# A change to a kernel

A Trainium2 kernel in Tile for eight cores. Each change is traced through the code before it is run; then its result is given, and at the end why.

## The inputs

From the reference program:

~~~python
kernel_name = 'mk_adaln_ffn_d2_seqx_r8_b6a31a'
~~~

The reference program's inputs, by name, type and shape, before any split over the cores:

~~~text
x: bfloat16 [8, 128, 128]
cond_1024: bfloat16 [8, 128]
L0_cond_Wx: bfloat16 [128, 128]
L0_cond_Wh: bfloat16 [128, 128]
L0_cond_b: bfloat16 [128]
L0_ffn_Wg: bfloat16 [16, 128]
L0_ffn_W1: bfloat16 [16, 128, 128]
L0_ffn_b1: bfloat16 [16, 128]
L0_ffn_W2: bfloat16 [16, 128, 128]
L0_ffn_b2: bfloat16 [16, 128]
L0_ffn_W3: bfloat16 [16, 128, 128]
L0_ffn_b3: bfloat16 [16, 128]
L1_cond_weight: bfloat16 [128, 128]
L1_ffn_W1: bfloat16 [512, 128]
L1_ffn_b1: bfloat16 [512]
L1_ffn_W2: bfloat16 [128, 512]
L1_ffn_b2: bfloat16 [128]
~~~

## The kernel

This version passes the check below.

~~~python
import concourse.bass as bass
import concourse.tile as tile
from concourse import mybir
from concourse.masks import make_identity
BF = mybir.dt.bfloat16
F16 = mybir.dt.float16
F32 = mybir.dt.float32
I16 = mybir.dt.int16
I32 = mybir.dt.int32
ACTF = mybir.ActivationFunctionType
ALU = mybir.AluOpType
AX = mybir.AxisListType
ET = mybir.EngineType
T = 128
D = 128
E = 16
H = 512
NCH = 4
CW = T // NCH
NA = 5
NP = 15
NI = 12
KL = NP + NI
KM = 21
TOL_LAST = 2.0 ** -12
TOL_MOE = 2.0 ** -9
def input_shard_spec():
    allc = ("core_a", "core_b", "hbm")
    return {"x": (allc, None, None), "cond_1024": (allc, None)}
def kernel(tc, ins, outs):
    nc = tc.nc
    sb = tc.tile_pool(name="sb", bufs=1)
    ps = tc.tile_pool(name="ps", bufs=1, space=bass.MemoryType.PSUM)
    with sb as sb, ps as ps:
        with tc.manual_schedule(engines={ET.PE, ET.Activation, ET.DVE, ET.SP, ET.Pool}):
            Kernel(tc, nc, ins, outs[0], sb, ps).run()
class Kernel:
    def __init__(self, tc, nc, ins, out, sb, ps):
        self.tc, self.nc, self.ins, self.out, self.sb, self.ps = tc, nc, ins, out, sb, ps
        self.bg = []
        self.npe = 0
        self.fbank = None
        self.credit = dict(PE=0.0, ACT=0.0, DVE=0.0)
    def bank(self, i, shape, dt, name):
        return self.ps.tile(shape, dt, tag=f"b{i}", name=name)
    def t(self, shape, dt, name):
        return self.sb.tile(shape, dt, name=name, tag=name.rstrip("_"))
    def add(self, eng, cost, fn):
        self.bg.append((eng, cost, fn))
    def gap(self, n):
        self.bg.extend([("GAP", 0, None)] * n)
    def slot(self, pe=0.0, act=0.0, dve=0.0):
        c = self.credit
        for e, v in (("PE", pe), ("ACT", act), ("DVE", dve)):
            c[e] = min(c[e] + v, 250.0 if e != "PE" else 110.0)
        while self.bg:
            eng, cost, fn = self.bg[0]
            if eng == "GAP":
                self.bg.pop(0)
                return
            if eng != "POOL":
                if c[eng] <= 0:
                    return
                c[eng] -= cost
            self.bg.pop(0)
            self.npe += eng == "PE"
            fn()
    def fill(self, q, n=128):
        if self.fbank is not None:
            self.nc.tensor.matmul(self.fbank[:, 0:n], lhsT=self.ident[:], rhs=self.onesb[:, 0:n], start=True, stop=True)
            return
        self.nc.tensor.matmul(self.B[q][:, 0:4, :], lhsT=self.onesb[:], rhs=self.zer[:].rearrange("p (a b) -> p a b", b=CW), start=False, stop=True, skip_group_check=True)
    def flush(self):
        while self.bg:
            eng, cost, fn = self.bg.pop(0)
            if fn is not None:
                fn()
    def run(self):
        nc = self.nc
        self.loads()
        self.recur()
        self.check()
        self.moe(True)
        self.tail(True)
        with self.tc.If(self.okv < 2 * D):
            self.redo()
        self.gather()
    def loads(self):
        nc, ins, t = self.nc, self.ins, self.t
        sync, act, gp = nc.sync, nc.scalar, nc.gpsimd
        self.xn = t([T, D], BF, "xn")
        sync.dma_start(out=self.xn[:], in_=ins["x"][0])
        self.brow = t([1, D], BF, "brow")
        act.dma_start(out=self.brow[:], in_=ins["L0_cond_b"].rearrange("(o d) -> o d", o=1))
        self.wx = t([D, D], BF, "wx")
        sync.dma_start(out=self.wx[:], in_=ins["L0_cond_Wx"][:, :])
        self.wh = t([D, D], BF, "wh")
        act.dma_start(out=self.wh[:], in_=ins["L0_cond_Wh"][:, :])
        act.preload_act_table_set("silu_and_others")
        self.ident = t([128, 128], BF, "ident")
        make_identity(nc, self.ident[:])
        self.condc = t([D, 1], BF, "condc")
        gp.dma_start(out=self.condc[:], in_=ins["cond_1024"].rearrange("o d -> d o"))
        self.zer = t([128, 128], BF, "zer")
        nc.vector.memset(self.zer[:], 0.0)
        self.ones1 = t([1, 128], BF, "ones1")
        nc.vector.memset(self.ones1[:], 1.0)
        self.hb = [t([D, T + 1], F16, f"hb{i}") for i in range(2)]
        self.dl = [t([D, T + 1], F16, f"dl{i}") for i in range(4)]
        for a in self.hb + self.dl:
            nc.vector.memset(a[:, 0:1], 0.0)
        self.onesb = t([128, 128], BF, "onesb")
        nc.vector.memset(self.onesb[:], 1.0)
        self.g12 = t([T, 12], F32, "g12")
        gp.memset(self.g12[:], 1e30)
        self.m20 = t([T, 20], F32, "m20")
        gp.memset(self.m20[:], 1e30)
        self.gg = t([T, H + 2], F32, "gg")
        gp.memset(self.gg[:, H:H + 2], 1e-5)
        self.v1T = t([128, H], BF, "v1T")
        sync.dma_start_transpose(out=self.v1T[:], in_=ins["L1_ffn_W1"][:, :])
        self.cw = t([D, D], BF, "cw")
        gp.dma_start(out=self.cw[:], in_=ins["L1_cond_weight"][:, :])
        self.v2n = t([D, H], BF, "v2n")
        gp.dma_start(out=self.v2n[:], in_=ins["L1_ffn_W2"][:, :])
        self.b1n = t([128, 128], BF, "b1n")
        gp.memset(self.b1n[:], 0.0)
        gp.dma_start(out=self.b1n[0:E, :], in_=ins["L0_ffn_b1"][:, :])
        self.b3n = t([128, 128], BF, "b3n")
        gp.memset(self.b3n[:], 0.0)
        gp.dma_start(out=self.b3n[0:E, :], in_=ins["L0_ffn_b3"][:, :])
        self.b2n = t([E, 128], BF, "b2n")
        gp.dma_start(out=self.b2n[:], in_=ins["L0_ffn_b2"][:, :])
        self.c1b = t([128, H], BF, "c1b")
        gp.dma_start(out=self.c1b[:], in_=ins["L1_ffn_b1"].rearrange("(o h) -> o h", o=1).broadcast_to([128, H]))
        self.c2b = t([128, D], BF, "c2b")
        gp.dma_start(out=self.c2b[:], in_=ins["L1_ffn_b2"].rearrange("(o h) -> o h", o=1).broadcast_to([128, D]))
        self.w1T = t([128, E, 128], BF, "w1T")
        self.w3T = t([128, E, 128], BF, "w3T")
        self.w2T = t([128, E, 128], BF, "w2T")
        self.wgT = t([D, E], BF, "wgT")
        for dst, nm in ((self.w1T, "L0_ffn_W1"), (self.w3T, "L0_ffn_W3"), (self.w2T, "L0_ffn_W2")):
            sync.dma_start_transpose(out=dst[:].rearrange("p e b -> p (e b)"), in_=ins[nm].rearrange("e a b -> (e a) b"))
        sync.dma_start_transpose(out=self.wgT[:], in_=ins["L0_ffn_Wg"][:, :])
    def recur(self):
        nc, t, bank = self.nc, self.t, self.bank
        wx, wh = self.wx, self.wh
        self.xT = xT = t([D, T], BF, "xT")
        whn = t([D, D], BF, "whn")
        NB = NP - NA + 2
        NS = NA - 1
        B = self.B = [bank(4 + q, [D, 16, CW], F32, f"jb{q}") for q in range(NCH)]
        for q in range(NCH):
            nc.tensor.matmul(B[q][:], lhsT=self.zer[:], rhs=self.zer[:, 0:CW].unsqueeze(1).broadcast_to([128, 16, CW]), start=True, stop=True)
        xTp = bank(0, [D, T], BF, "xTp")
        nc.tensor.transpose(out=xTp[:], in_=self.xn[:], identity=self.ident[:])
        nc.vector.tensor_copy(out=xT[:], in_=xTp[:])
        xw = B[3][:, 12:16, :].rearrange("p a b -> p (a b)")
        A = [bank(q, [D, NS, CW], F32, f"ja{q}") for q in range(NCH)]
        nc.tensor.matmul(xw, lhsT=self.brow[:], rhs=self.ones1[:], start=False, stop=True, skip_group_check=True)
        for q in (1, 2, 3, 0):
            nc.tensor.matmul(A[q][:], lhsT=self.brow[:], rhs=self.ones1[:, 0:NS * CW], start=True, stop=False)
        nc.tensor.matmul(xw, lhsT=wx[:], rhs=xT[:], start=False, stop=True, skip_group_check=True)
        for q in range(NCH):
            rhs = xT[:, q * CW:(q + 1) * CW].unsqueeze(1).broadcast_to([D, NS, CW])
            nc.tensor.matmul(A[q][:], lhsT=wx[:], rhs=rhs, start=False, stop=True)
        nc.tensor.matmul(A[0][:, :, 0], lhsT=wh[:], rhs=self.condc[:].broadcast_to([D, NS]), start=False, stop=True, skip_group_check=True)
        for q in range(NCH):
            nc.scalar.activation(out=self.hb[1][:, q * CW + 1:(q + 1) * CW + 1], in_=xw[:, q * CW:(q + 1) * CW], func=ACTF.Tanh)
        for q in range(NCH):
            nc.vector.tensor_copy(out=B[q][:, 0:NB, :], in_=xw[:, q * CW:(q + 1) * CW].unsqueeze(1).broadcast_to([D, NB, CW]))
        nc.vector.tensor_scalar(out=whn[:], in0=wh[:], scalar1=-1.0, scalar2=None, op0=ALU.mult)
        self.prep()
        hb, dl = self.hb, self.dl
        for k in range(2, NP + 1):
            if k == NA + 1:
                self.fbank = bank(3, [128, 128], F32, "fbank")
            src, dst = hb[(k - 1) % 2], hb[k % 2]
            for q in range(NCH):
                pt, s = (A[q], k - 2) if k <= NA else (B[q], k - 1 - NA)
                if k == NA + 1 and q == 0:
                    nc.tensor.matmul(B[0][:, 0:NB, 0], lhsT=wh[:], rhs=self.condc[:].broadcast_to([D, NB]), start=False, stop=True, skip_group_check=True)
                if k > 1:
                    nc.tensor.matmul(pt[:, s, :], lhsT=wh[:], rhs=src[:, q * CW:(q + 1) * CW], start=False, stop=True, skip_group_check=True)
                nc.scalar.activation(out=dst[:, q * CW + 1:(q + 1) * CW + 1], in_=pt[:, s, :], func=ACTF.Tanh)
                if k > NA:
                    n = self.npe
                    self.slot(pe=90, act=35, dve=119)
                    if self.npe == n:
                        self.fill(q, 96)
        H0 = hb[NP % 2]
        self.H0 = H0
        self.hm = t([D, T], F16, "hm")
        t32 = [[t([D, CW], F32, f"t32_{i}{q}") for q in range(NCH)] for i in range(2)]
        self.experts(True)
        for k in range(NP + 1, KL + 1):
            j = k - NP - 1
            for q in range(NCH):
                z = B[q][:, NB - 2 + j % 2, :]
                if j < 2:
                    nc.tensor.matmul(z, lhsT=wh[:], rhs=H0[:, q * CW:(q + 1) * CW], start=False, stop=True, skip_group_check=True)
                elif j > 2:
                    nc.tensor.matmul(z, lhsT=whn[:], rhs=dl[(k - 3) % 4][:, q * CW:(q + 1) * CW], start=False, stop=True, skip_group_check=True)
                if j > 0:
                    nc.tensor.matmul(z, lhsT=wh[:], rhs=dl[(k - 1) % 4][:, q * CW:(q + 1) * CW], start=False, stop=True, skip_group_check=True)
                tt = t32[k % 2][q]
                nc.scalar.activation(out=tt[:], in_=z, func=ACTF.Tanh)
                nc.vector.tensor_tensor(out=dl[k % 4][:, q * CW + 1:(q + 1) * CW + 1], in0=tt[:], in1=H0[:, q * CW + 1:(q + 1) * CW + 1], op=ALU.subtract)
                if k == KM and q == NCH - 1:
                    nc.gpsimd.tensor_tensor(out=self.hm[:], in0=H0[:, 1:T + 1], in1=dl[k % 4][:, 1:T + 1], op=ALU.add)
                    self.gap(7)
                    self.experts(False)
                if j >= 1:
                    n = self.npe
                    self.slot(pe=120, act=85, dve=70)
                    if self.npe == n:
                        self.fill((q + 1) % NCH)
        self.dK, self.dP = dl[KL % 4], dl[(KL - 1) % 4]
    def check(self):
        gp, t = self.nc.gpsimd, self.t
        H0, dK = self.H0[:, 1:T + 1], self.dK[:, 1:T + 1]
        c1 = t([D, T], F32, "c1")
        c2 = t([D, T], F32, "c2")
        self.ok = t([D, 2, T], BF, "ok")
        gp.tensor_tensor(out=c1[:], in0=dK, in1=self.dP[:, 1:T + 1], op=ALU.subtract)
        gp.tensor_tensor(out=c2[:], in0=self.hm[:], in1=H0, op=ALU.subtract)
        gp.tensor_tensor(out=c2[:], in0=c2[:], in1=dK, op=ALU.subtract)
        for i, (c, tol) in enumerate(((c1, TOL_LAST), (c2, TOL_MOE))):
            gp.tensor_tensor(out=c[:], in0=c[:], in1=c[:], op=ALU.mult)
            gp.tensor_scalar(out=self.ok[:, i, :], in0=c[:], scalar1=tol * tol, scalar2=None, op0=ALU.is_le)
    def redo(self):
        nc, t, bank = self.nc, self.t, self.bank
        H0, dK = self.H0, self.dK
        f32 = t([D, T], F32, "f32")
        def base():
            z = bank(0, [D, T], F32, "zf")
            nc.tensor.matmul(z[:], lhsT=self.brow[:], rhs=self.ones1[:], start=True, stop=False)
            nc.tensor.matmul(z[:], lhsT=self.wx[:], rhs=self.xT[:], start=False, stop=False)
            nc.tensor.matmul(z[:], lhsT=self.wh[:], rhs=H0[:, 0:T], start=False, stop=True)
            nc.tensor.matmul(z[:, 0:1], lhsT=self.wh[:], rhs=self.condc[:], start=False, stop=True, skip_group_check=True)
            return z
        with self.tc.For_i(0, T):
            z = base()
            nc.scalar.activation(out=H0[:, 1:T + 1], in_=z[:], func=ACTF.Tanh)
        nc.vector.memset(dK[:], 0.0)
        with self.tc.For_i(0, T):
            z = base()
            nc.tensor.matmul(z[:], lhsT=self.wh[:], rhs=dK[:, 0:T], start=False, stop=True, skip_group_check=True)
            nc.scalar.activation(out=f32[:], in_=z[:], func=ACTF.Tanh)
            nc.vector.tensor_tensor(out=dK[:, 1:T + 1], in0=f32[:], in1=H0[:, 1:T + 1], op=ALU.subtract)
        nc.vector.tensor_tensor(out=self.hm[:], in0=H0[:, 1:T + 1], in1=dK[:, 1:T + 1], op=ALU.add)
        self.moe(False)
        self.tail(False)
    def prep(self):
        nc, t, bank = self.nc, self.t, self.bank
        scale = 1.0 / (128.0 ** 0.5)
        ys = t([D, 1], F32, "ys")
        pr = t([D, D], F32, "pr")
        prs = t([D, D], BF, "prs")
        self.cwm = t([D, D], BF, "cwm")
        nc.gpsimd.tensor_scalar(out=ys[:], in0=self.condc[:], scalar1=scale, scalar2=None, op0=ALU.mult)
        nc.gpsimd.tensor_scalar(out=pr[:], in0=self.cw[:], scalar1=ys[:], scalar2=None, op0=ALU.mult)
        nc.gpsimd.tensor_tensor(out=prs[:], in0=pr[:], in1=pr[:], op=ALU.mult)
        dps = [None, None]
        dc = t([D, 1], F32, "dc")
        dp = t([D, 1], F32, "dp")
        mh = t([D, 1], F32, "mh")
        nc.gpsimd.memset(mh[:], -0.5)
        dh = t([D, 1], BF, "dh")
        dhf = t([D, 1], F32, "dhf")
        dlo = t([D, 1], F32, "dlo")
        dgh = t([D, D], BF, "dgh")
        dgl = t([D, D], BF, "dgl")
        def dmm():
            dps[0] = bank(0, [D, 1], F32, "dps")
            nc.tensor.matmul(dps[0][:], lhsT=prs[:], rhs=self.onesb[:, 0:1], start=True, stop=True)
        def dbc():
            dps[1] = bank(0, [D, D], F32, "dpb")
            nc.tensor.matmul(dps[1][:], lhsT=self.onesb[:], rhs=dgh[:], start=True, stop=False)
        def dbc2():
            nc.tensor.matmul(dps[1][:], lhsT=self.onesb[:], rhs=dgl[:], start=False, stop=True)
        def dpow():
            nc.vector.tensor_scalar(out=dc[:], in0=dps[0][:], scalar1=1e-8, scalar2=None, op0=ALU.add)
            nc.gpsimd.tensor_tensor(out=dp[:], in0=dc[:], in1=mh[:], op=ALU.pow)
            nc.gpsimd.tensor_copy(out=dh[:], in_=dp[:])
            nc.gpsimd.tensor_copy(out=dhf[:], in_=dh[:])
            nc.gpsimd.tensor_tensor(out=dlo[:], in0=dp[:], in1=dhf[:], op=ALU.subtract)
            nc.gpsimd.tensor_scalar(out=dgh[:], in0=self.ident[:], scalar1=dhf[:], scalar2=None, op0=ALU.mult)
            nc.gpsimd.tensor_scalar(out=dgl[:], in0=self.ident[:], scalar1=dlo[:], scalar2=None, op0=ALU.mult)
        v = nc.vector
        srcs = (self.v1T[:], self.v2n[:])
        asum = t([128, 2], F32, "asum")
        hl = t([128, 4], BF, "hl")
        tmp = t([128, 2], F32, "tmp")
        self.ws = t([128, 2], F32, "ws")
        rw = t([128, 2], F32, "rw")
        wi = t([128, 2, H], I16, "wi")
        mp = [None]
        for i in range(2):
            self.add("DVE", 600, lambda i=i: v.tensor_reduce(out=asum[:, i:i + 1], in_=srcs[i], axis=AX.X, op=ALU.add, apply_absolute_value=True))
        self.add("DVE", 70, lambda: v.tensor_copy(out=hl[:, 0:2], in_=asum[:]))
        self.add("DVE", 70, lambda: v.tensor_tensor(out=hl[:, 2:4], in0=asum[:], in1=hl[:, 0:2], op=ALU.subtract))
        self.gap(7)
        def mm():
            mp[0] = bank(1, [128, 4], F32, "mp")
            nc.tensor.matmul(mp[0][:], lhsT=self.onesb[:], rhs=hl[:], start=True, stop=True)
        self.add("PE", 30, mm)
        self.add("PE", 30, dmm)
        self.gap(2)
        self.add("DVE", 70, lambda: v.tensor_reduce(out=tmp[:], in_=mp[0][:].rearrange("p (a b) -> p b a", b=2), axis=AX.X, op=ALU.add))
        self.add("DVE", 70, lambda: v.tensor_scalar(out=self.ws[:], in0=tmp[:], scalar1=1.0 / 65536.0, scalar2=1e-5, op0=ALU.mult, op1=ALU.max))
        self.add("DVE", 70, lambda: v.reciprocal(out=rw[:], in_=self.ws[:]))
        self.add("DVE", 70, dpow)
        for i in (1, 0):
            self.add("DVE", 200, lambda i=i: v.tensor_scalar(out=wi[:, i, 0:256], in0=srcs[i][:, 0:256], scalar1=rw[:, i:i + 1], scalar2=None, op0=ALU.mult))
            self.add("DVE", 200, lambda i=i: v.tensor_scalar(out=wi[:, i, 256:512], in0=srcs[i][:, 256:512], scalar1=rw[:, i:i + 1], scalar2=None, op0=ALU.mult))
            for h in range(2):
                self.add("DVE", 135, lambda i=i, h=h: v.tensor_scalar(out=srcs[i][:, h * 256:h * 256 + 256], in0=wi[:, i, h * 256:h * 256 + 256], scalar1=1.0, scalar2=-1.0, op0=ALU.min, op1=ALU.max))
        self.v2T = t([128, 4, D], BF, "v2T")
        vp = [None]
        for r in range(4):
            def tr(r=r):
                if r == 0:
                    vp[0] = bank(1, [128, 4, D], BF, "v2p")
                nc.tensor.transpose(out=vp[0][:, r, :], in_=self.v2n[:, r * 128:(r + 1) * 128], identity=self.ident[:])
            self.add("PE", 107, tr)
        for r in range(2):
            self.add("DVE", 200, lambda r=r: v.tensor_copy(out=self.v2T[:, 2 * r:2 * r + 2, :], in_=vp[0][:, 2 * r:2 * r + 2, :]))
        self.gap(10)
        self.add("PE", 107, dbc)
        self.add("PE", 107, dbc2)
        self.gap(3)
        self.add("DVE", 260, lambda: v.scalar_tensor_tensor(out=self.cwm[:], in0=dps[1][:], scalar=ys[:], in1=self.cw[:], op0=ALU.mult, op1=ALU.mult))
    def up(self, g, bk):
        nc = self.nc
        u = [None, None]
        self.u[g] = u
        pres, mms = [], []
        for i, (bn, w) in enumerate(((self.b1n, self.w1T), (self.b3n, self.w3T))):
            for j in range(4):
                def pre(i=i, j=j, bn=bn):
                    if j == 0:
                        if bk[i] == 3:
                            self.fbank = None
                        u[i] = self.bank(bk[i], [128, 4, T], F32, f"u{i}_{g}")
                    nc.tensor.matmul(u[i][:, j, :], lhsT=bn[:], rhs=self.ident[:, 4 * g + j:4 * g + j + 1].broadcast_to([128, T]), start=(j == 0), stop=True, skip_group_check=True)
                pres.append(pre)
                def mm(i=i, j=j, w=w):
                    nc.tensor.matmul(u[i][:, j, :], lhsT=w[:, 4 * g + j, :], rhs=self.hm[:], start=False, stop=True, skip_group_check=True)
                mms.append(mm)
        return pres, mms
    def experts(self, first):
        if first:
            self.u = [None] * 4
            self.mm01 = []
            for g in range(2):
                pres, mms = self.up(g, (2 * g, 2 * g + 1))
                self.mm01 += mms
                for f in pres:
                    self.add("PE", 75, f)
        else:
            for f in self.mm01:
                self.add("PE", 75, f)
    def moe(self, first):
        nc, t, bank = self.nc, self.t, self.bank
        v, a = nc.vector, nc.scalar
        g12, m20 = self.g12, self.m20
        if first:
            self.flush()
        else:
            for g in range(2):
                for fs in self.up(g, (2 * g, 2 * g + 1)):
                    for f in fs:
                        f()
        scp = bank(6, [T, E], F32, "scp")
        nc.tensor.matmul(scp[:], lhsT=self.H0[:, 1:T + 1], rhs=self.wgT[:], start=True, stop=False)
        nc.tensor.matmul(scp[:], lhsT=self.dK[:, 1:T + 1], rhs=self.wgT[:], start=False, stop=True)
        a1 = [t([128, 4, T], BF, f"a1_{g}") for g in range(4)]
        a2 = [t([128, 4, T], BF, f"a2_{g}") for g in range(4)]
        y = [None] * 4
        ident = self.ident
        def silu(g):
            a.activation(out=a1[g][:], in_=self.u[g][0][:], func=ACTF.Silu)
        def mul(g, j, n=1):
            v.tensor_tensor(out=a2[g][:, j:j + n, :], in0=self.u[g][1][:, j:j + n, :], in1=a1[g][:, j:j + n, :], op=ALU.mult)
        def down(g, bk):
            y[g] = bank(bk, [T, 4, D], F32, f"y_{g}")
            for j in range(4):
                nc.tensor.matmul(y[g][:, j, :], lhsT=a2[g][:, j, :], rhs=self.w2T[:, 4 * g + j, :], start=(j == 0), stop=True, skip_group_check=True)
        silu(0)
        p2, m2 = self.up(2, (4, 5))
        p3, m3 = self.up(3, (7, 6))
        for f in p2[:4] + m2[:4] + p2[4:] + m2[4:] + p3[:4] + m3[:4]:
            f()
        v.tensor_reduce(out=g12[:, 0:4], in_=scp[:].rearrange("p (g k) -> p g k", k=4), axis=AX.X, op=ALU.max)
        xg = t([T, E], F32, "xg")
        v.tensor_scalar(out=xg[:], in0=scp[:], scalar1=1e-20, scalar2=None, op0=ALU.add)
        sg = t([T, E], F32, "sg")
        a.activation(out=sg[:], in_=xg[:], func=ACTF.Silu)
        silu(1)
        g8 = t([T, 8], F32, "g8")
        v.max(out=g8[:], in_=g12[:, 0:10])
        rx = t([T, E], F32, "rx")
        v.reciprocal(out=rx[:], in_=xg[:])
        gr = t([T, 10], F32, "gr")
        v.match_replace(out=gr[:], in_to_replace=g8[:], in_values=g12[:, 0:10], imm_value=2e30)
        mul(0, 0)
        v.scalar_tensor_tensor(out=m20[:, 0:16].rearrange("p (g k) -> p g k", k=4), in0=gr[:, 0:4].unsqueeze(2).broadcast_to([T, 4, 4]), scalar=1e30,
                               in1=scp[:].rearrange("p (g k) -> p g k", k=4), op0=ALU.subtract, op1=ALU.min)
        for f in p3[4:] + m3[4:]:
            f()
        s = t([T, E], F32, "s")
        v.tensor_tensor(out=s[:], in0=sg[:], in1=rx[:], op=ALU.mult)
        mul(0, 1)
        m8 = t([T, 8], F32, "m8")
        v.max(out=m8[:], in_=m20[:])
        mul(0, 2, 2)
        down(0, 0)
        silu(2)
        silu(3)
        mr = t([T, 20], F32, "mr")
        v.match_replace(out=mr[:], in_to_replace=m8[:], in_values=m20[:], imm_value=2e30)
        mul(1, 0)
        wsel = t([T, E], F32, "wsel")
        wsum = t([T, 1], F32, "wsum")
        v.scalar_tensor_tensor(out=wsel[:], in0=mr[:, 0:16], scalar=1.5e30, in1=s[:], op0=ALU.is_ge, op1=ALU.mult, accum_out=wsum[:])
        mul(1, 1)
        wrs = t([T, 1], F32, "wrs")
        v.reciprocal(out=wrs[:], in_=wsum[:])
        mul(1, 2)
        wgt = t([T, E], F32, "wgt")
        v.tensor_scalar(out=wgt[:], in0=wsel[:], scalar1=wrs[:], scalar2=2.5, op0=ALU.mult, op1=ALU.mult)
        wgb = t([T, E], BF, "wgb")
        v.tensor_copy(out=wgb[:], in_=wgt[:])
        ysb = t([T, E, D], BF, "ysb")
        def ev_act(e):
            a.activation(out=ysb[:, e, :], in_=y[e // 4][:, e % 4, :], func=ACTF.Copy, scale=wgt[:, e:e + 1])
        def ev_dve(e, n):
            g, j = e // 4, e % 4
            v.tensor_tensor(out=ysb[:, e:e + n, :], in0=y[g][:, j:j + n, :], in1=wgt[:, e:e + n].unsqueeze(2).broadcast_to([T, n, D]), op=ALU.mult)
        def acc(es, last=False):
            for e in es:
                nc.tensor.matmul(x1a[:], lhsT=ysb[:, e, :], rhs=ident[:], start=False, stop=last and e == es[-1])
        wTp = bank(1, [E, T], BF, "wTp")
        nc.tensor.transpose(out=wTp[:], in_=wgb[:], identity=ident[:])
        wT = t([E, T], BF, "wT")
        for e in range(3):
            ev_act(e)
        a.copy(out=wT[:], in_=wTp[:])
        ev_act(3)
        mul(1, 3)
        down(1, 2)
        x1a = bank(3, [D, T], F32, "x1a")
        nc.tensor.matmul(x1a[:], lhsT=self.xn[:], rhs=ident[:], start=True, stop=False)
        mul(2, 0, 4)
        down(2, 4)
        mul(3, 0, 4)
        down(3, 7)
        nc.tensor.matmul(x1a[:], lhsT=self.b2n[:], rhs=wT[:], start=False, stop=False)
        acc((0, 1, 2, 3))
        ev_dve(4, 4)
        for e in (12, 13, 14, 15):
            ev_act(e)
        acc((4, 5, 6, 7))
        ev_dve(8, 4)
        acc((12, 13, 8, 9, 10, 11, 14, 15), last=True)
        a.preload_act_table_set("gelu_and_others")
        z = self.z = bank(0, [T, D + 1], F32, "z")
        v.memset(z[:, D:D + 1], 1e-5)
        self.x1T = t([D, T], BF, "x1T")
        v.tensor_copy(out=self.x1T[:], in_=x1a[:])
    def tail(self, first):
        nc, t, bank = self.nc, self.t, self.bank
        v = nc.vector
        x1T, ident, gg, z = self.x1T, self.ident, self.gg, self.z
        fb = bank(2, [128, 128], F32, "fb")
        def fill(n):
            for _ in range(n):
                nc.tensor.matmul(fb[:], lhsT=ident[:], rhs=self.onesb[:], start=True, stop=True)
        nc.tensor.matmul(z[:, 0:D], lhsT=x1T[:], rhs=self.cwm[:], start=True, stop=True)
        if first:
            cnt = bank(4, [1, T], F32, "cnt")
            for i in range(2):
                nc.tensor.matmul(cnt[:], lhsT=self.onesb[:, 0:1], rhs=self.ok[:, i, :], start=(i == 0), stop=(i == 1))
            self.flag = t([1, 1], I32, "flag")
        x1p = bank(1, [T, D], F32, "x1q")
        nc.tensor.matmul(x1p[:], lhsT=x1T[:], rhs=ident[:], start=True, stop=True)
        fill(10)
        am1 = t([T, 1], F32, "am1")
        v.tensor_reduce(out=am1[:], in_=z[:], axis=AX.X, op=ALU.max, apply_absolute_value=True)
        r1 = t([T, 1], F32, "r1")
        v.reciprocal(out=r1[:], in_=am1[:])
        if first:
            v.tensor_reduce(out=self.flag[:], in_=cnt[:], axis=AX.X, op=ALU.min)
        al = t([T, 1], F32, "al")
        v.scalar_tensor_tensor(out=al[:], in0=am1[:], scalar=1.0 / 127.0, in1=self.ws[:, 0:1], op0=ALU.mult, op1=ALU.mult)
        zi = t([T, D], I16, "zi")
        v.tensor_scalar(out=zi[:], in0=z[:, 0:D], scalar1=r1[:], scalar2=127.0, op0=ALU.mult, op1=ALU.mult)
        xb = t([T, D], F32, "xb")
        v.tensor_tensor(out=xb[:], in0=x1p[:], in1=self.c2b[:], op=ALU.add)
        zT_ps = bank(5, [D, T], BF, "zT_ps")
        nc.tensor.transpose(out=zT_ps[:], in_=zi[:].bitcast(BF), identity=ident[:])
        fill(4)
        zqT = t([D, T], BF, "zqT")
        v.tensor_scalar(out=zqT[:], in0=zT_ps[:].bitcast(I16), scalar1=-128.0, scalar2=127.0, op0=ALU.max, op1=ALU.min)
        hh = t([T, H], F32, "hh")
        hps = []
        cut = 200
        cuts = ((0, cut), (cut, H))
        for i, (c0, c1) in enumerate(cuts):
            hp = bank(3 + i, [T, c1 - c0], F32, f"hp{i}")
            nc.tensor.matmul(hp[:], lhsT=zqT[:], rhs=self.v1T[:, c0:c1], start=True, stop=True)
            hps.append(hp)
        fill(22)
        for i, (c0, c1) in enumerate(cuts):
            v.scalar_tensor_tensor(out=hh[:, c0:c1], in0=hps[i][:], scalar=al[:], in1=self.c1b[:, c0:c1], op0=ALU.mult, op1=ALU.add)
            nc.scalar.activation(out=gg[:, c0:c1], in_=hh[:, c0:c1], func=ACTF.Gelu)
        v.tensor_reduce(out=gg[:, H:H + 1], in_=gg[:, 0:cut], axis=AX.X, op=ALU.max, apply_absolute_value=True)
        am2 = t([T, 1], F32, "am2")
        v.tensor_reduce(out=am2[:], in_=gg[:, cut:H + 2], axis=AX.X, op=ALU.max, apply_absolute_value=True)
        r2 = t([T, 1], F32, "r2")
        v.reciprocal(out=r2[:], in_=am2[:])
        be = t([T, 1], F32, "be")
        v.scalar_tensor_tensor(out=be[:], in0=am2[:], scalar=1.0 / 127.0, in1=self.ws[:, 1:2], op0=ALU.mult, op1=ALU.mult)
        gi = t([T, 4, 128], I16, "gi")
        gqT = t([128, 4, T], BF, "gqT")
        op_ = bank(5, [T, D], F32, "op")
        gT = [bank(6, [128, 2, T], BF, "gT0"), bank(7, [128, 2, T], BF, "gT1")]
        for i in range(2):
            v.tensor_scalar(out=gi[:, 2 * i:2 * i + 2, :].rearrange("p a b -> p (a b)"), in0=gg[:, 256 * i:256 * i + 256], scalar1=r2[:], scalar2=127.0, op0=ALU.mult, op1=ALU.mult)
            for r in range(2):
                nc.tensor.transpose(out=gT[i][:, r, :], in_=gi[:, 2 * i + r, :].bitcast(BF), identity=ident[:])
        for i in range(2):
            v.tensor_scalar(out=gqT[:, 2 * i:2 * i + 2, :], in0=gT[i][:].bitcast(I16), scalar1=-128.0, scalar2=127.0, op0=ALU.max, op1=ALU.min)
            for r in (2 * i, 2 * i + 1):
                nc.tensor.matmul(op_[:], lhsT=gqT[:, r, :], rhs=self.v2T[:, r, :], start=(r == 0), stop=(r == 3))
        if first:
            self.okv = nc.values_load(self.flag[0:1, 0:1], min_val=0, max_val=2 * D)
            self.mine = t([T, D], BF, "mine")
        v.scalar_tensor_tensor(out=self.mine[:], in0=op_[:], scalar=be[:], in1=xb[:], op0=ALU.mult, op1=ALU.add)
    def gather(self):
        nc, tc, t = self.nc, self.tc, self.t
        every = t([T, 8, D], BF, "every")
        with tc.collective(replica_groups=[list(range(8))], shared_outs=[every[:]], sems=1) as cc:
            (recv,) = cc.sems
            inc = cc.remote_dma_broadcast_einops(every[:], self.mine[:], remote_sem=recv, repeat="R (a b) f -> S (R a) b f", sizes=dict(b=8))
            cc.wait_inc(recv, inc, acquire=[every[:]])
        nc.sync.dma_start(out=self.out.rearrange("r (a b) f -> (r a) b f", b=8), in_=every[:])
~~~

## The check

Each version is built for the chip and then run in the instruction-level simulator with its race detector on. The run must end, and the outputs must be finite and agree with the reference within bounds. A version can fail by a data race, a semaphore race, a deadlock, NaN or inf, wrong values, a read of memory that it has not written, or a refusal by the build. The simulator fills memory that was never written with NaN and refuses most reads of bytes that still belong to an earlier tile. Tile gives a tile its slot at its first write; tiles of one tag take their slots in the order in which the code first writes them, while other ready work may be reordered; a deadlock over slots is found when the kernel is built. The race detector takes semaphore waits and drains, with what follows from them, as order. Queue order serves between TensorE's matmuls and transposes, except in the row-tile case below; on another engine it does not order a compute instruction's write after an earlier compute instruction's read, whatever the distance. It also counts as data races, when nothing orders them, two engines on one PSUM bank and 32-partition quadrant, reads included; two matmuls from different row tiles of one tiling mode into one bank and quadrant; and two Pool instructions in which different Q7 cores both read or both write the same 16 partitions, the cores being counted from each operand's start partition. A wait on an engine's compute instruction covers its earlier compute instructions. Most reads of SBUF or PSUM bytes last written under another tensor's name are refused, padding included.

## Change 1, to the kernel above

~~~diff
--- before.py
+++ after.py
@@ -1,6 +1,8 @@
 import concourse.bass as bass
 import concourse.tile as tile
 from concourse import mybir
+from concourse.kernels.custom_comms.operand import get_peer_info
+from concourse.libnrt import PhysicalAddress, logical_to_physical_core_id
 from concourse.masks import make_identity
 BF = mybir.dt.bfloat16
 F16 = mybir.dt.float16
@@ -539,10 +541,17 @@
             self.mine = t([T, D], BF, "mine")
         v.scalar_tensor_tensor(out=self.mine[:], in0=op_[:], scalar=be[:], in1=xb[:], op0=ALU.mult, op1=ALU.add)
     def gather(self):
-        nc, tc, t = self.nc, self.tc, self.t
-        every = t([T, 8, D], BF, "every")
-        with tc.collective(replica_groups=[list(range(8))], shared_outs=[every[:]], sems=1) as cc:
-            (recv,) = cc.sems
-            inc = cc.remote_dma_broadcast_einops(every[:], self.mine[:], remote_sem=recv, repeat="R (a b) f -> S (R a) b f", sizes=dict(b=8))
-            cc.wait_inc(recv, inc, acquire=[every[:]])
-        nc.sync.dma_start(out=self.out.rearrange("r (a b) f -> (r a) b f", b=8), in_=every[:])
+        nc, tc = self.nc, self.tc
+        dr = tc.tile_pool(name="dr", bufs=1, space=bass.MemoryType.DRAM)
+        with dr as dr:
+            every = dr.tile([8, T, D], BF, name="every")
+            with tc.collective(replica_groups=[list(range(8))], shared_outs=[every[:]], sems=1) as cc:
+                (recv,) = cc.sems
+                for arm in tc.SwitchCoreId(engines=[ET.Pool, ET.SP], n=128):
+                    r = arm.logical % 8
+                    pas = [PhysicalAddress.from_phys(logical_to_physical_core_id(arm.logical - r + i, 0), node_id=0) for i in range(8)]
+                    to = [get_peer_info(pa, pas[0]) for pa in pas]
+                    cc.remote_dma(every[r], self.mine[:], remote_sem=recv, pid=to[r].peer_pid, routing_id=to[r].peer_routing_id, dma_engine_mask=to[r].peer_dma_mask)
+                    if r == 0:
+                        cc.wait_inc(recv, sum(bin(p.peer_dma_mask).count("1") for p in to), acquire=[every[:]])
+                        nc.sync.dma_start(out=self.out[:, :, :], in_=every[:])
~~~

### Trace

1. Hunk one adds two imports, `get_peer_info` and `PhysicalAddress, logical_to_physical_core_id`; no memory is touched. Hunk two rewrites `gather`. The SBUF tile `every` of shape [128, 8, 128] goes away. A DRAM pool `dr`, `bufs=1`, gives `every` as [8, 128, 128] BF. `remote_dma_broadcast_einops` becomes one `cc.remote_dma` per core inside a `SwitchCoreId` over Pool and SP with 128 arms. `cc.wait_inc` and the store to `self.out` move under `if r == 0:`. The single semaphore `recv` stays. No PSUM bank and no SBUF tag is added.

2. Space. The SBUF `every` took 8 * 128 * 2 = 2048 bytes per partition, and that is now free. The DRAM tile holds 8 * 128 * 128 * 2 = 262144 bytes, small against the HBM. Nothing here can run out.

3. Indices by hand. For logical core 0, r = 0, and `pas` lists the physical addresses of logical cores 0 to 7. For core 3, r = 3, `arm.logical - r` is 0, and the same eight addresses result. For core 7, r = 7, again 0 to 7. For arm 127, r = 7 and the base is 120, an arm that an eight-core run does not enter. So all eight live cores agree on `pas[0]` as core 0, provided that they carry logical numbers 0 to 7.

4. Source and destination. `cc.remote_dma(every[r], self.mine[:], ...)` moves [128, 128] BF to [128, 128] BF. Partition 0 of core 3's `mine` lands in `every[3, 0, :]`, partition 127 in `every[3, 127, :]`. Dtypes match, so no cast is involved. The SBUF side has its partitions in dim 0 and a contiguous row of 256 bytes. The destination is DRAM, and DMA may write there. The eight senders write disjoint 32 KiB rows, so no two writes overlap.

5. Is `mine` complete when it is sent? The last writer in the ordinary path is `v.scalar_tensor_tensor(out=self.mine[:], ...)` on VectorE; in the guarded path `redo` ends with `self.tail(False)`, which writes the same tile. Both stand earlier in the trace than `gather`, and the DMA names `self.mine[:]` as its input, so the dependency is tracked. Padding plays no part, because all 128 columns are written. That access has its writer.

6. Is the semaphore count right? Core 0 waits for `sum(bin(p.peer_dma_mask).count("1") for p in to)`. Each entry `to[i]` is built from `get_peer_info(pas[i], pas[0])`, and sender i uses precisely `to[i].peer_dma_mask`. Thus the sum runs over the same eight masks as the senders use, core 0's own send included. The Trainium skill (DMA: Bandwidth & Descriptors) says that a participating engine's last descriptor is a strongly ordered +1 write, landing after that engine's data. If each masked engine posts one such write, the sum is reached only when all eight shares are complete. How `remote_dma` turns a mask into increments is not printed, so the count rests on that one premise.

7. Could the wait pass early, or be met by a different set of increments? All senders share `recv`, and several DMAs on one semaphore are a hazard when the wait is for a partial total. Here the wait is for the whole total, so no proper subset of the increments meets it. There is one wait and one round. A semaphore race does not follow.

8. Is the DRAM read ordered? On core 0, `nc.sync.dma_start(out=self.out[:, :, :], in_=every[:])` follows `wait_inc(..., acquire=[every[:]])` in the same arm. The acquire names the whole tile, and all of its eight rows were covered in step 4. The read therefore has both a writer for every byte and a wait in front of it. The layout also agrees: the old store spread `(r a) b f` over partitions, whereas the new one is [8, 128, 128] onto [8, 128, 128] with the same row-major meaning. Core 0's output is the right one.

9. Can a core hang? Cores 1 to 7 do not execute the wait, and their own `recv` receives nothing, since every send has core 0 as its destination. No core waits on an increment that nobody makes. How the collective's entry and exit act when only one arm acquires the shared output is not printed, so no verdict is drawn from it.

10. What do cores 1 to 7 write to their output? The old body ran `remote_dma_broadcast_einops` to all eight and then, on every core without a condition, `nc.sync.dma_start(out=self.out.rearrange(...), in_=every[:])`. In the new body the only line that names `self.out` is inside `if r == 0:`. Running the arms: r = 0 stores; r = 1 sends row 1 and ends; r = 4 sends row 4 and ends; r = 7 sends row 7 and ends. No other method of the class writes `self.out`; `self.out` appears solely in `__init__` and `gather`. So seven cores end without a single byte in their output tensor.

11. Could those seven outputs be one shared tensor, filled by core 0? `input_shard_spec` shards only `x` and `cond_1024`; nothing printed shards or shares the output. The old code had each core collect all eight shares and store the full [8, 128, 128], which is what a replicated output on each core calls for. The code contains no line that makes core 0's `self.out` visible under another core's name. If the comparison takes just core 0's copy, the omission goes unseen; the lines shown do not settle that.

12. If the other copies are compared, what do they hold? DRAM never written is filled with NaN by the simulator, so the outputs of cores 1 to 7 would be NaN from the first element and would fail the finiteness requirement. This is independent of the schedule.

13. Weighing. The transfer into core 0 holds together: disjoint rows, matching masks, a full-total wait and an acquire before the read. The mask count and the one-arm acquire are lesser doubts. The main fault is the missing store on seven cores, certain on every schedule as soon as their outputs are looked at. The forecast is NaN in those outputs, with a substantial remaining chance of a pass if only the first core's output is compared.

Verdict before the run: it produces NaN or inf (chance of passing: 42 in 100).

### Result

The version passed the check.

## Why change 1 passed

A near version produced NaN or inf:

~~~text
concourse.bass_interp.WorkerFailure: Worker process crashed during simulation: 3 (exit code 1), 5 (exit code 1), 6 (exit code 1), 7 (exit code 1), 8 (exit code 1)
Worker 3 raised bass_rust.NonfiniteError: every_1246 has 131072 nan elements, 100%
(The other workers' errors are in this exception's `raised`, and on stderr.)
~~~

From that version to this one:

~~~diff
--- before.py
+++ after.py
@@ -548,5 +548,5 @@
             with tc.collective(replica_groups=[list(range(8))], shared_outs=[every[:]], sems=1) as cc:
                 (recv,) = cc.sems
-                for arm in tc.SwitchCoreId(engines=[ET.Pool], n=128):
+                for arm in tc.SwitchCoreId(engines=[ET.Pool, ET.SP], n=128):
                     r = arm.logical % 8
                     pas = [PhysicalAddress.from_phys(logical_to_physical_core_id(arm.logical - r + i, 0), node_id=0) for i in range(8)]
@@ -555,3 +555,3 @@
                     if r == 0:
                         cc.wait_inc(recv, sum(bin(p.peer_dma_mask).count("1") for p in to), acquire=[every[:]])
-            nc.sync.dma_start(out=self.out[:, :, :], in_=every[:])
+                        nc.sync.dma_start(out=self.out[:, :, :], in_=every[:])
~~~

The risky place is the read of `every` in DRAM. Every `cc.remote_dma` goes to the peer that `get_peer_info(pa, pas[0])` is built for, core 0, so only core 0's `every` is ever filled: eight disjoint rows, 8 * 128 * 128 = 131072 elements.

`cc.wait_inc` itself executes nothing. It makes this core's later accesses to the `acquire=` buffer wait for the announced count. In core 0's arm the store reads `every` after that announcement, so it waits for the sum over the same eight masks that the senders use.

The rule that decides the case: bytes of a bf16 DRAM tile that were never written are NaN, and a `dma_start` that reads them fails (the near version's message). The line that keeps it right is the store indented under `if r == 0:`. The near version had it after the join, so every core ran it. A store there waits for the largest total over the arms, and the join pads the arms that announced less up to that total, so a core that receives nothing does not hang but reads its unfilled tile. Worker 3 raised `every_1246 has 131072 nan elements, 100%`, the whole tile, as expected on a core that receives nothing; five workers crashed, and only worker 3's error is printed here. Since the store is on `nc.sync`, `ET.SP` joins the arm engines.

The seven cores without a store passed as well, so likely one core's complete `self.out` is enough for the check. The printed text does not say whether the output is shared or only one copy is compared.

On a chip. No chip run of this version is shown, and a pass in the simulator leaves that open.

The trace in hindsight. Step 13 went wrong, following steps 10 to 12. Step 11 left open whether the outputs of cores 1 to 7 are compared ("the lines shown do not settle that"), yet step 13 ranked the missing store as the main fault. It assumed, unchecked, that each core's copy must be written. The code showed only this much: `self.out[:, :, :]` in core 0's arm stores all eight rows, so one output is complete, and the other seven would merely repeat it. With no read of `every` on those cores, no printed line meets NaN there; a failure on those cores needs the premise that step 11 had not established.

Steps 7 and 9 treat `cc.wait_inc` as something core 0 executes. It only declares a count, so cores 1 to 7 miss no wait, and step 9's conclusion stands. No send reaches their `recv`, but the join pads their arms up to core 0's total, which also answers step 9's open question about a count announced in one arm only. The second doubt, the mask count in step 6, is not a fault in the passing version: the run ended with correct values. Steps 3, 4 and 8 recount correctly.

To carry over. When a broadcast to all cores becomes sends to one core, check that every read of the receive buffer sits in the receiver's arm behind its acquire. Treat the missing stores on other cores as a fault only once it is known that their outputs are compared.
